# Macaron transformer block: routed-expert FFN, softmax attention, routed-expert FFN

A Trainium2 kernel in raw Bass, and a series of changes to it. Each change is traced through the code, then its result is given.

The kernel takes 2048 tokens of width 128 in four chunks of 512 and runs a gated mixture of 64 experts, then full softmax attention, then the experts again, each with a residual into `x`. In each expert pass a chunk makes 33 units: TensorE forms `hid`, ScalarE applies Silu, Vector multiplies by the gates, ScalarE and Vector or GpSimd split the result into high and low parts, and TensorE accumulates the down product in `yacc`. Products are formed from high and low parts in three matmuls. Four single PSUM banks serve several uses in turn: `bank[0]` and `bank[1]` hold `yacc` and `ob`, `bank[2]` and `bank[3]` are `mp`, `mq` and `tb`, and `bank[1]` and `bank[3]` also take gates, `bank[1]` some weights and `bank[0]` the last chunk's projection. All order between engines comes from explicit semaphores; `link` also makes Vector or GpSimd wait for its own instruction.

## The inputs

The reference program's inputs, by name, type and shape:

~~~text
L0_attn_x: float32 [1, 2048, 128]
L0_attn_Wq: float32 [128, 128]
L0_attn_Wk: float32 [128, 128]
L0_attn_Wv: float32 [128, 128]
L0_ffn_centroids: float32 [64, 128]
L0_ffn_expert_biases: float32 [64]
L0_ffn_Ws_up: float32 [128, 64]
L0_ffn_Ws_down: float32 [64, 128]
L0_ffn_W_up: float32 [64, 128, 64]
L0_ffn_W_down: float32 [64, 64, 128]
~~~

## The kernel

This version passes the check below. Parts that the changes do not touch are left out, as marked.

~~~python
import itertools
from contextlib import ExitStack
import concourse.bass as bass
from concourse import mybir
F32 = mybir.dt.float32
F32R = mybir.dt.float32r
ALU = mybir.AluOpType
ACT = mybir.ActivationFunctionType
AX = mybir.AxisListType.X
P = 128
CH = 512
TPC = CH // P
EPS = 1e-5
TOP = 8
LAG = 4
NG, NGP = 3, 5
NH = 4
NB = 6
EARLY = 4
STORE = 30
GT = 2
PRE = 8
LEAD = 2
T_XT, T_AFF = 12, 13
SHARE = (0, 0, 1, 7)
LOWEST = -3.4e38
TINY = 1e-15
def macaron_kernel(nc, x_d, wup_d, wdn_d, wsup_d, wsdn_d, cent_d, bias_d, wq_d, wk_d, wv_d, gates_d, out_d):
    T, D = x_d.shape
    E = cent_d.shape[1]
    F = wsup_d.shape[1]
    assert D == P and 2 * F == P and 2 * E == P and T % CH == 0
    NT = T // P
    NCH = T // CH
    PAIRS = E // 2
    UNITS = PAIRS + 1
    NQ = NT // GT
    GW = GT * P
    KB = T // CH
    NORM = 1.0 / float(D) ** 0.5
    NR = 4
    WP = 8
    PW = E * F // WP
    x_v = x_d.rearrange("(t p) d -> p t d", p=P)
    out_v = out_d.rearrange("(t p) d -> p t d", p=P)
    with ExitStack() as ctx:
        def sb(name, shape, dt=F32, stack=ctx):
            return stack.enter_context(nc.sbuf_tensor(name, shape, dt))
        def sem(name):
            return ctx.enter_context(nc.semaphore(name))
# ... lines 51 to 63 left out
        v = [sb("v_hi", [P, NT, D], F32R), sb("v_lo", [P, NT, D], F32R)]
        SM = E + F + 2 * D
        small = [sb("small_hi", [P, SM], F32R), sb("small_lo", [P, SM], F32R)]
        wsdn = [sb("wsdn_hi", [F, D], F32R), sb("wsdn_lo", [F, D], F32R)]
        bias = sb("bias", [P, E])
        mhalf = sb("mhalf", [P, TPC])
        cen = [s[:, 0:E] for s in small]
        wsup = [s[:, E:E + F] for s in small]
        wv, wqk = ([s[:, E + F + i * D:E + F + (i + 1) * D] for s in small] for i in range(2))
        LOADED = E + F + D
        cwT = sb("cwT", [P, CH], F32R)
        stat = sb("stat", [P, 2, TPC, 6])
        mv = sb("mv", [P, 2, TPC, 2])
# ... lines 77 to 110 left out
        bank = [ctx.enter_context(nc.psum_tensor(f"bank{i}", [P, CH], F32)) for i in range(4)]
        lrow = ctx.enter_context(nc.psum_tensor("lrow", [P, 4 * CH], F32))
        hid = [lrow[:, i * CH:(i + 1) * CH] for i in range(NH)]
        gate = [bank[3][:, :], bank[1][:, :]]
        yacc = [bank[0], bank[1]]
        mp, mq = bank[2], bank[3]
        tb, ob = [bank[2], bank[3]], [bank[0], bank[1]]
        s_x = [sem(f"x_in{c}") for c in range(NCH)]
        s_small, s_bias = sem("small_in"), sem("bias_in")
        s_raw = [sem(f"raw_in{i}") for i in range(NR)]
        s_out = sem("out_stored")
        s_pool = sem("pool_step")
        s_id, s_spread = sem("ident_made"), sem("spread_made")
        s_wh, s_wl = sem("small_hi_made"), sem("small_lo_made")
# ... lines 125 to 146 left out
        def chunk(parts, c):
            return [a[:, c * CH:(c + 1) * CH] for a in parts]
        def proj_bank(c):
            return bank[0][:, :] if c == NCH - 1 else mq[:, :]
        def values(c, h):
            return v[h][:, c * TPC:(c + 1) * TPC, :]
        def early_unit(u, n):
            return n % NCH == 0 and 1 <= u <= EARLY
        def nth_gated(u, n):
            return n * PAIRS + u
        def nth_spread(u, n):
            return n // NCH * EARLY + u - 1
        def landed(u, n):
            slot, last = (nth_gated(u, n) - 1) % NB, nth_gated(u, n) - 1
            return sum(not early_unit(w % PAIRS + 1, w // PAIRS) for w in range(slot, last + 1, NB))
        def slot_of(u, n):
            return (nth_gated(u, n) - 1) % NB
        def on_pool(u):
            return u % 3 != 0
        def lows(U, pool):
            units = [u for u in range(UNITS) if on_pool(u) == pool]
            return U // UNITS * len(units) + sum(u <= U % UNITS for u in units)
        def wait_low(eng, U):
            pool = on_pool(U % UNITS)
            eng.wait_ge(s_glop if pool else s_glo, lows(U, pool))
        def flat(t):
            return t[:, :, :].rearrange("p t d -> p (t d)")
        def gated_at(U):
            if on_pool(U % UNITS):
                return gated[:, (lows(U, True) - 1) % NG, :]
            return hid[U % NH]
        def low_part(eng, U):
            m = P if U % UNITS else F
            eng.wait_ge(s_ghi, U + 1)
            return eng.tensor_tensor(gpart[1][0:m, U % NGP, :], gated_at(U)[0:m, :],
                                     gpart[0][0:m, U % NGP, :].bitcast(F32), ALU.subtract)
# ... lines 183 to 187 left out
        def piece(k, part):
            w = (wup[part], flat(wdn[part]))[k % 2]
            return w[:, (k // 2) * PW:(k // 2 + 1) * PW]
        block = ctx.enter_context(nc.Block())
        @block.sync
        def _(sp):
            def load_x(c):
                sp.dma_start(x[:, c * TPC:(c + 1) * TPC, :], x_v[:, c * TPC:(c + 1) * TPC, :]).then_inc(s_x[c], 16)
            load_x(0)
            for src, lo, n in ((cent_d, 0, E), (wsup_d, E, F), (wv_d, E + F, D),
                               (wq_d, LOADED, D), (wk_d, LOADED + D, D)):
                sp.dma_start(raws[:, lo:lo + n], src).then_inc(s_small, 16)
            sp.dma_start(rawd[:, :], wsdn_d).then_inc(s_small, 16)
            sp.dma_start(bias[:, :], bias_d.partition_broadcast(P)).then_inc(s_bias, 16)
            def load_piece(k):
                if k >= NR:
                    sp.wait_ge(s_w, k - NR + 1)
                src = (wup_d, wdn_d)[k % 2][:, (k // 2) * PW:(k // 2 + 1) * PW]
                sp.dma_start(raw[:, k % NR, :], src).then_inc(s_raw[k % NR], 16)
            for k in range(PRE + NR):
                if NR <= k < NR + NCH - 1:
                    load_x(k - NR + 1)
                load_piece(k)
            def store_gates(n):
                sp.wait_ge(s_gates, n + 1)
                sp.dma_start(gates_d[n], gates[:, :]).then_inc(s_gout, 16)
            pieces = iter(range(PRE + NR, 2 * WP))
            for n in range(2 * NCH):
                if n % NCH == 0:
                    store_gates(n)
                sp.wait_ge(s_gout, 16 * (n + 1))
                for u in range(1, UNITS):
                    if early_unit(u, n):
                        continue
                    w = nth_gated(u, n)
                    if n == 0 and w > NB + EARLY:
                        for k in itertools.islice(pieces, 1):
                            load_piece(k)
                    if u == STORE and n % NCH != NCH - 1:
                        store_gates(n + 1)
                    if w > NB:
                        sp.wait_ge(s_gated, w - NB)
                    for e in range(2):
                        sp.dma_start(wide[e * F:(e + 1) * F, slot_of(u, n), :],
                                     gates_d[n, 2 * u - 2 + e, :].partition_broadcast(F)
                                     ).then_inc(s_wide[slot_of(u, n)], 16)
            for c in range(NCH):
                sp.wait_ge(e_x, NCH + c + 1)
                sp.dma_start(out_v[:, c * TPC:(c + 1) * TPC, :], x[:, c * TPC:(c + 1) * TPC, :]).then_inc(s_out, 16)
            sp.wait_ge(s_out, 16 * NCH)
        @block.gpsimd
        def _(pool):
            steps = [0]
            def link(ins):
                steps[0] += 1
                ins.then_inc(s_pool, 1)
                pool.wait_ge(s_pool, steps[0])
            def rstd(k, n, stats, done):
                pool.wait_ge(stats, n + 1)
                ve, y = (rs[:, k, i, :] for i in range(2))
                link(nc.gpsimd.tensor_scalar(ve, mv[:, k, :, 1], EPS, None, ALU.add))
                nc.gpsimd.tensor_tensor(y, ve, mhalf[:, :], ALU.pow).then_inc(done, 1)
            def piece_lo(k):
                pool.wait_ge(s_whi, k + 1)
                nc.gpsimd.tensor_tensor(piece(k, 1), raw[:, k % NR, :], piece(k, 0).bitcast(F32), ALU.subtract).then_inc(s_w, 1)
            def weights(n):
                pool.wait_ge(p_sil, n + 1)
                pool.wait_ge(p_top, n + 1)
                link(nc.gpsimd.tensor_tensor(rec[:, :, :], rec[:, :, :], sil[:, :, :], ALU.mult))
                nc.gpsimd.tensor_tensor(rec[:, :, :], rec[:, :, :], rest[:, :, :], ALU.mult).then_inc(p_w, 1)
            def normed_weights(n):
                pool.wait_ge(p_inv, n + 1)
                inv = wsum[:, 1, :].unsqueeze(2).to_broadcast([P, TPC, E])
                nc.gpsimd.tensor_tensor(cw2[:, :, 0:E], rec[:, :, :], inv, ALU.mult).then_inc(p_cw, 1)
            def value_parts(c):
                pool.wait_ge(e_xn, TPC * (c + 1))
                nc.gpsimd.tensor_copy(values(c, 0), xn2[:, :, :]).then_inc(e_vhi, 1)
                pool.wait_ge(e_vhi, c + 1)
                nc.gpsimd.tensor_tensor(values(c, 1), xn2[:, :, :], values(c, 0).bitcast(F32), ALU.subtract).then_inc(e_v, 1)
            link(nc.gpsimd.memset(ident[:, :], 0.0))
            nc.gpsimd.affine_select(out=ident[:, :], in_=ident[:, :], compare_op=ALU.not_equal, fill=1.0,
                                    base=0, pattern=[[-1, P]], channel_multiplier=1).then_inc(s_id, 1)
            link(nc.gpsimd.memset(mhalf[:, :], -0.5))
            for f in range(2):
                for c in range(NCH):
                    n = f * NCH + c
                    if c == 0:
                        rstd(0, n, p_st, p_rs)
                    if n == 0:
                        for k in range(PRE):
                            piece_lo(k)
                    for u in range(UNITS):
                        if on_pool(u):
                            low_part(nc.gpsimd, n * UNITS + u).then_inc(s_glop, 1)
                        if n == 0 and u % 2 == 0 and PRE + u // 2 < 2 * WP:
                            piece_lo(PRE + u // 2)
                        if c + 1 < NCH:
                            if u == 3:
                                rstd(0, n + 1, p_st, p_rs)
                            if u == 18:
                                weights(n + 1)
                            if u == 21:
                                normed_weights(n + 1)
                        if f == 0 and c and u == 14:
                            rstd(1, c - 1, e_st, e_rs)
                        if f == 0 and c and u == 18:
                            value_parts(c - 1)
                if f == 0:
                    rstd(1, NCH - 1, e_st, e_rs)
                    value_parts(NCH - 1)
        @block.scalar
        def _(act):
            def silu_unit(u, n):
                U = n * UNITS + u
                m = P if u else F
                act.wait_ge(s_hid, U + 1)
                dst = hid[U % NH]
                if early_unit(u, n):
                    if nth_gated(u, n) > NB:
                        act.wait_ge(s_gated, nth_gated(u, n) - NB)
                    dst = wide[:, slot_of(u, n), :]
                nc.scalar.activation(dst[0:m, :], hid[U % NH][0:m, :], ACT.Silu).then_inc(s_silu, 1)
            def hi_unit(u, n):
                U = n * UNITS + u
                m = P if u else F
                if u:
                    act.wait_ge(s_gated, nth_gated(u, n))
                else:
                    act.wait_ge(s_silu, U + 1)
                if U >= NGP:
                    act.wait_ge(s_down, U - NGP + 1)
                nc.scalar.copy(gpart[0][0:m, U % NGP, :], gated_at(U)[0:m, :]).then_inc(s_ghi, 1)
            def pro_hi(n):
                act.wait_ge(p_xT, n + 1)
                nc.scalar.copy(xnT[n // NCH][0][:, n % 2, :], mp[:, :]).then_inc(p_hi, 1)
            def pro_sil(n):
                act.wait_ge(p_affs, n + 1)
                nc.scalar.activation(sil[:, :, :], aff[n // NCH][:, :, :], ACT.Silu).then_inc(p_sil, 1)
            def pro_cwT(n):
                act.wait_ge(p_cwT, n + 1)
                if n % NCH == 0:
                    nc.scalar.copy(cwT[:, :], mp[:, :]).then_inc(p_cwr, 1)
                if n:
                    act.wait_ge(s_gout, 16 * n)
                nc.scalar.copy(gates[:, :], mp[0:E, :]).then_inc(s_gates, 1)
            def epi_y(n):
                act.wait_ge(s_down, (n + 1) * UNITS)
                if n:
                    act.wait_ge(e_yT, n)
                nc.scalar.mul(yT[:, :], yacc[n % 2][:, :], 0.5).then_inc(e_y, 1)
            def epi_hi(c):
                act.wait_ge(e_xT, c + 1)
                nc.scalar.copy(chunk(kT, c)[0], mq[:, :]).then_inc(e_hi, 1)
            def epi_proj_hi(c):
                act.wait_ge(e_pr, c + 1)
                nc.scalar.copy(chunk(qT, c)[0], proj_bank(c)).then_inc(e_prhi, 1)
            def turned_hi():
                act.wait_ge(w_T, 1)
                nc.scalar.copy(qT[0][:, 0:2 * D], bank[1][:, 0:2 * D]).then_inc(w_hi, 1)
            def qk_hi():
                act.wait_ge(w_A, 1)
                nc.scalar.copy(wqk[0], bank[1][:, 2 * D:3 * D]).then_inc(w_Ahi, 1)
            def piece_hi(k):
                act.wait_ge(s_raw[k % NR], 16 * (k // NR + 1))
                nc.scalar.copy(piece(k, 0), raw[:, k % NR, :]).then_inc(s_whi, 1)
            def make_sel():
                cols = spread[:, 0:2 * EARLY].bitcast(F32).rearrange("p (i e) -> p i e", e=2)
                nc.scalar.copy(sel[:, :, :, :], cols.unsqueeze(3).to_broadcast([P, EARLY, 2, F])).then_inc(s_sel, 1)
            act.wait_ge(s_small, 16 * 6)
            nc.scalar.copy(small[0][:, 0:LOADED], raws[:, 0:LOADED]).then_inc(s_wh, 1)
            nc.scalar.copy(wsdn[0][:, :], rawd[:, :]).then_inc(s_wh, 1)
            act.wait_ge(s_spread, 1)
            make_sel()
            for f in range(2):
                for c in range(NCH):
# ... lines 363 to 376 left out
                    for u in range(UNITS):
# ... lines 378 to 391 left out
                            if u == 5:
                                epi_y(n - 1)
                            if f == 0 and u == 21:
                                epi_hi(c - 1)
                            if f == 0 and u == 25:
                                epi_proj_hi(c - 1)
                        if n == 0 and u == 10:
                            qk_hi()
                    if c == NCH - 1:
                        hi_unit(UNITS - 1, n)
                        epi_y(n)
                        if f == 0:
                            epi_hi(c)
                if f == 0:
                    def exp_bank(t, j):
                        if j == 0:
                            act.wait_ge(a_mx, t + 1)
                        if t:
                            act.wait_ge(a_t, KB * (t - 1) + j + 1)
                        nc.scalar.activation(prow[:, j * CH:(j + 1) * CH], lrow[:, j * CH:(j + 1) * CH], ACT.Exp,
                                             bias=nmax[:, t % 2:t % 2 + 1], accum_out=psums[:, t, j:j + 1]).then_inc(a_exp, 1)
                    def turn_hi(t, q):
                        act.wait_ge(a_t, 4 * t + q + 1)
                        if t // GT >= 2 and t % GT == 0 and q == 0:
                            act.wait_ge(a_o, t // GT - 1)
                        nc.scalar.copy(pT[0][:, t // GT % 2, 4 * q:4 * q + 4, t % GT * P:(t % GT + 1) * P],
                                       tb[q % 2][:, :].rearrange("p (k n) -> p k n", n=P)).then_inc(a_thi, 1)
                    def o_copy(g):
                        act.wait_ge(a_o, g + 1)
                        if g:
                            act.wait_ge(a_oT, g)
                        nc.scalar.copy(oT[0][:, :], ob[g % 2][:, 0:GW]).then_inc(a_oc, 1)
                    for t in range(NT):
                        if t == T_XT:
                            pro_hi(NCH)
                        exp_bank(t, 0)
                        exp_bank(t, 1)
                        turn_hi(t, 0)
                        if t % GT == 0 and t // GT >= 2:
                            o_copy(t // GT - 2)
                        exp_bank(t, 2)
                        turn_hi(t, 1)
                        exp_bank(t, 3)
                        turn_hi(t, 2)
                        turn_hi(t, 3)
                        if t == 0:
                            epi_proj_hi(NCH - 1)
                    pro_sil(NCH)
                    o_copy(NQ - 2)
                    make_sel()
                    o_copy(NQ - 1)
                    for u in range(LEAD):
                        silu_unit(u, NCH)
                    pro_cwT(NCH)
        @block.vector
        def _(dve):
            steps = [0]
            def link(ins):
                steps[0] += 1
                ins.then_inc(s_dve, 1)
                dve.wait_ge(s_dve, steps[0])
            def gate_unit(u, n):
                U = n * UNITS + u
                if u == 0:
                    return
                dve.wait_ge(s_silu, U + 1)
                if on_pool(u) and lows(U, True) > NG:
                    dve.wait_ge(s_glop, lows(U, True) - NG)
                g = wide[:, slot_of(u, n), :]
                if early_unit(u, n):
                    dve.wait_ge(s_gate, nth_spread(u, n) + 1)
                    a, b = g, gate[(u + 1) % 2]
                else:
                    dve.wait_ge(s_wide[slot_of(u, n)], 32 * landed(u, n))
                    a, b = hid[U % NH], g
                nc.vector.tensor_tensor(gated_at(U), a, b, ALU.mult).then_inc(s_gated, 1)
            def lo_unit(u, n):
                if not on_pool(u):
                    low_part(nc.vector, n * UNITS + u).then_inc(s_glo, 1)
            def raw_stats(k, c, tiles):
                for i in tiles:
                    ins = nc.vector.bn_stats(stat[:, k, i, :], x[:, c * TPC + i, :])
                return ins
            def stats(k, c, done, tiles=range(TPC)):
                link(raw_stats(k, c, tiles))
                for i in range(TPC):
                    ins = nc.vector.bn_aggr(mv[:, k, i, :], stat[:, k, i, :])
                ins.then_inc(done, 1)
            def normed(k, n, c, dst, ready, done, tiles=range(TPC)):
                if 0 in tiles:
                    dve.wait_ge(ready, n + 1)
                    ve, y, t, r = (rs[:, k, i, :] for i in range(4))
                    link(nc.vector.tensor_tensor(t, y, ve, ALU.mult))
                    link(nc.vector.scalar_tensor_tensor(out=t, in0=t, scalar=-0.5, in1=y, op0=ALU.mult, op1=ALU.mult))
                    link(nc.vector.scalar_tensor_tensor(out=r, in0=t, scalar=1.5, in1=y, op0=ALU.add, op1=ALU.mult))
                for i in tiles:
                    nc.vector.tensor_scalar(dst[:, i, :], x[:, c * TPC + i, :], mv[:, k, i, 0:1],
                                            rs[:, k, 3, i:i + 1], ALU.subtract, ALU.mult).then_inc(done, 1)
            def pro_lo(n):
                dve.wait_ge(p_hi, n + 1)
                hi, lo = (a[:, n % 2, :] for a in xnT[n // NCH])
                nc.vector.tensor_tensor(lo, mp[:, :], hi.bitcast(F32), ALU.subtract).then_inc(p_lo, 1)
            def bc(ap):
                return ap.unsqueeze(1).to_broadcast([P, TPC, E])
            def pro_aff(n, step):
                f = n // NCH
                ps = mp[:, 0:TPC * E].rearrange("p (t e) -> p t e", e=E)
                if step == 0:
                    dve.wait_ge(p_aff, n + 1)
                    link(nc.vector.tensor_scalar(rec[:, :, :], ps, 0.0, 2 * TINY, ALU.is_ge, ALU.mult))
                    nc.vector.scalar_tensor_tensor(out=aff[f][:, :, :], in0=ps, scalar=TINY, in1=rec[:, :, :],
                                                   op0=ALU.subtract, op1=ALU.add).then_inc(p_affs, 1)
                else:
                    nc.vector.tensor_tensor(biased[f][:, :, :], ps, bc(bias[:, :]), ALU.add).then_inc(p_bias, 1)
            def pro_top(n, step):
                b = biased[n // NCH]
                if step == 0:
                    dve.wait_ge(p_affs, n + 1)
                    nc.vector.reciprocal(rec[:, :, :], aff[n // NCH][:, :, :])
                if step == 1:
                    dve.wait_ge(p_bias, n + 1)
                    for i in range(TPC):
                        ins = nc.vector.max(top[:, i, :], b[:, i, :])
                    ins.then_inc(p_max, 1)
                if step == 2:
                    dve.wait_ge(p_max, n + 1)
                    for i in range(TPC):
                        ins = nc.vector.match_replace(rest[:, i, :], top[:, i, :], b[:, i, :], LOWEST)
                    link(ins)
                    nc.vector.tensor_tensor(rest[:, :, :], rest[:, :, :], b[:, :, :], ALU.not_equal).then_inc(p_top, 1)
            def first_weights(n):
                dve.wait_ge(p_sil, n + 1)
                dve.wait_ge(p_top, n + 1)
                link(nc.vector.tensor_tensor(rec[:, :, :], rec[:, :, :], sil[:, :, :], ALU.mult))
                nc.vector.tensor_tensor(rec[:, :, :], rec[:, :, :], rest[:, :, :], ALU.mult).then_inc(p_w, 1)
                pro_sum(n)
                dve.wait_ge(p_inv, n + 1)
                inv = wsum[:, 1, :].unsqueeze(2).to_broadcast([P, TPC, E])
                nc.vector.tensor_tensor(rest[:, :, :].bitcast(F32R), rec[:, :, :], inv, ALU.mult)
                link(nc.vector.tensor_tensor(cw2[:, :, 0:E], rec[:, :, :], inv, ALU.mult))
                nc.vector.tensor_tensor(cw2[:, :, E:2 * E], cw2[:, :, 0:E], rest[:, :, :], ALU.subtract).then_inc(p_cw, 1)
            def pro_sum(n):
                dve.wait_ge(p_w, n + 1)
                link(nc.vector.tensor_reduce(wsum[:, 0, :], rec[:, :, :], AX, ALU.add))
                link(nc.vector.tensor_scalar(wsum[:, 0, :], wsum[:, 0, :], 1e-8, None, ALU.add))
                nc.vector.reciprocal(wsum[:, 1, :], wsum[:, 0, :]).then_inc(p_inv, 1)
            def epi_x(n, c):
                dve.wait_ge(e_yT, n + 1)
                nc.vector.tensor_tensor(x[:, c * TPC:(c + 1) * TPC, :], x[:, c * TPC:(c + 1) * TPC, :],
                                        mq[:, :].rearrange("p (t d) -> p t d", d=D), ALU.add).then_inc(e_x, 1)
            def epi_lo(c):
                dve.wait_ge(e_hi, c + 1)
                hi, lo = chunk(kT, c)
                nc.vector.tensor_tensor(lo, mq[:, :], hi.bitcast(F32), ALU.subtract).then_inc(e_lo, 1)
            def epi_proj_lo(c):
                dve.wait_ge(e_prhi, c + 1)
                hi, lo = chunk(qT, c)
                nc.vector.tensor_tensor(lo, proj_bank(c), hi.bitcast(F32), ALU.subtract).then_inc(e_prlo, 1)
            def turned_lo():
                dve.wait_ge(w_hi, 1)
                nc.vector.tensor_tensor(qT[1][:, 0:2 * D], bank[1][:, 0:2 * D], qT[0][:, 0:2 * D].bitcast(F32), ALU.subtract).then_inc(w_lo, 1)
            def qk_lo():
                dve.wait_ge(w_Ahi, 1)
                nc.vector.tensor_tensor(wqk[1], bank[1][:, 2 * D:3 * D], wqk[0].bitcast(F32), ALU.subtract).then_inc(w_Alo, 1)
            def epi_stats(c):
                dve.wait_ge(e_x, c + 1)
                stats(1, c, e_st)
            def max_bank(t, j):
                dve.wait_ge(a_l, KB * t + j + 1)
                return nc.vector.reduce_max(pmax[:, j:j + 1], lrow[:, j * CH:(j + 1) * CH], AX)
            def row_max(t):
                if t >= 2:
                    dve.wait_ge(a_exp, KB * (t - 1))
                nc.vector.tensor_reduce(nmax[:, t % 2:t % 2 + 1], pmax[:, :], AX, ALU.max, negate=True).then_inc(a_mx, 1)
            dve.wait_ge(s_x[0], 16)
            stats(0, 0, p_st)
            dve.wait_ge(s_id, 1)
            nc.vector.tensor_tensor(spread[:, :], ident[:, 0:E], ident[:, E:2 * E], ALU.add).then_inc(s_spread, 1)
            for f in range(2):
                for c in range(NCH):
                    n = f * NCH + c
                    if c == 0:
                        if f == 0:
                            normed(0, n, 0, xn[f], p_rs, p_xn)
                            dve.wait_ge(s_wh, 2)
                            for parts, whole, n_in in ((small, raws, LOADED), (wsdn, rawd, D)):
                                nc.vector.tensor_tensor(parts[1][:, 0:n_in], whole[:, 0:n_in], parts[0][:, 0:n_in].bitcast(F32),
                                                        ALU.subtract).then_inc(s_wl, 1)
                            dve.wait_ge(s_bias, 16)
                            pro_lo(n)
                            pro_aff(n, 0)
                            pro_aff(n, 1)
                            for step in range(3):
                                pro_top(n, step)
                            first_weights(n)
                    for u in range(UNITS):
                        gate_unit(u, n)
                        if n == 0 and u == 1:
                            turned_lo()
                        if u or c:
                            lo_unit(*((u - 1, n) if u else (UNITS - 1, n - 1)))
                        if c + 1 < NCH:
                            if u == 0:
                                if f == 0:
                                    dve.wait_ge(s_x[c + 1], 16)
# ... lines 597 to 617 left out
                        if c:
                            if u == 9:
                                epi_x(n - 1, c - 1)
                            if f == 0:
                                if u == 10:
                                    epi_stats(c - 1)
                                if u == 16:
                                    if c > 1:
                                        dve.wait_ge(e_v, c - 1)
                                    normed(1, c - 1, c - 1, xn2, e_rs, e_xn, (0, 1))
                                if u == 17:
                                    normed(1, c - 1, c - 1, xn2, e_rs, e_xn, (2, 3))
                                if u == 21:
                                    epi_lo(c - 1)
                                if u == 25:
                                    epi_proj_lo(c - 1)
                        if n == 0 and u == 11:
                            qk_lo()
                    if c == NCH - 1:
                        lo_unit(UNITS - 1, n)
                        epi_x(n, c)
                        if f == 0:
                            epi_stats(c)
                            max_bank(0, 0)
                            max_bank(0, 1)
                            dve.wait_ge(e_v, c)
                            normed(1, c, c, xn2, e_rs, e_xn)
                            max_bank(0, 2)
                            epi_lo(c)
                            link(max_bank(0, KB - 1))
                            row_max(0)
                if f == 0:
                    def turn_lo(t, q):
                        if t == 0 and q == 0:
                            dve.wait_ge(e_v, NCH)
                        dve.wait_ge(a_thi, 4 * t + q + 1)
                        at = (slice(None), t // GT % 2, slice(4 * q, 4 * q + 4), slice(t % GT * P, (t % GT + 1) * P))
                        nc.vector.tensor_tensor(pT[1][at], tb[q % 2][:, :].rearrange("p (k n) -> p k n", n=P),
                                                pT[0][at].bitcast(F32), ALU.subtract).then_inc(a_tlo, 1)
                    def inverse(g):
                        link(nc.vector.tensor_reduce(pinv[:, g % 2, :, 0], psums[:, GT * g:GT * (g + 1), :], AX, ALU.add))
                        link(nc.vector.reciprocal(pinv[:, g % 2, :, 1], pinv[:, g % 2, :, 0]))
                        link(nc.vector.tensor_scalar(pinv[:, g % 2, :, 0], pinv[:, g % 2, :, 1], NORM, None, ALU.mult))
                    def lo_o(g):
                        dve.wait_ge(a_oc, g + 1)
                        if g:
                            dve.wait_ge(a_oT, g)
                        nc.vector.tensor_tensor(oT[1][:, :], ob[g % 2][:, 0:GW], oT[0][:, :].bitcast(F32), ALU.subtract).then_inc(a_ol, 1)
                    def add_o(g):
                        dve.wait_ge(a_oT, g + 1)
                        inverse(g)
                        for i in range(GT):
                            ins = nc.vector.scalar_tensor_tensor(
                                out=x[:, GT * g + i, :], in0=ob[g % 2][:, GW + i * P:GW + (i + 1) * P],
                                scalar=pinv[:, g % 2, i, 0:1], in1=x[:, GT * g + i, :], op0=ALU.mult, op1=ALU.add)
                        ins.then_inc(a_x, 1)
                    for t in range(NT):
                        if t == T_XT:
                            normed(0, NCH, 0, xn[1], p_rs, p_xn)
                        for j in range(KB):
                            if t and j < KB - 1:
                                turn_lo(t - 1, j)
                                max_bank(t, j)
                                if t % GT == 1 and t // GT >= 2 and j == 0:
                                    lo_o(t // GT - 2)
                        if t:
                            link(max_bank(t, KB - 1))
                            row_max(t)
                            turn_lo(t - 1, KB - 1)
                        if t == 1:
                            epi_proj_lo(NCH - 1)
                        if t % GT == 1 and t // GT >= 2:
                            add_o(t // GT - 2)
                        if t == T_XT - 2:
                            stats(0, 0, p_st)
                        if t == T_XT:
                            pro_lo(NCH)
# ... lines 695 to 710 left out
        def _(pe):
            def product(out, a, b):
                nc.tensor.matmul(out, a[0], b[1], start=True, stop=False)
                nc.tensor.matmul(out, a[1], b[0], start=False, stop=False)
                return nc.tensor.matmul(out, a[0], b[0], start=False, stop=True)
            def up(u, n):
                U = n * UNITS + u
# ... lines 718 to 721 left out
                w = [a[:, (u - 1) * P:u * P] for a in wup] if u else wsup
                product(hid[U % NH][0:P if u else F, :], w, [a[:, n % 2, :] for a in xnT[n // NCH]]).then_inc(s_hid, 1)
            def spread_gate(u, n):
                if early_unit(u, n):
                    if u > 2:
                        pe.wait_ge(s_gated, nth_gated(u - 2, n))
                    if u == 1:
                        pe.wait_ge(s_sel, n // NCH + 1)
                        if n:
                            pe.wait_ge(a_tlo, 4 * NT)
                    if u == 2:
                        pe.wait_ge(*((a_x, NQ) if n else (w_lo, 1)))
                    one = sel[:, u - 1, :, :].rearrange("p e f -> p (e f)")
                    nc.tensor.matmul(gate[(u + 1) % 2], one, cwT[:, :], start=True, stop=True).then_inc(s_gate, 1)
            def down(u, n):
                U = n * UNITS + u
                m = P if u else F
                if n == 0 and u and (u - 1) % (PAIRS // WP) == 0:
                    pe.wait_ge(s_w, 2 * ((u - 1) // (PAIRS // WP)) + 2)
                if u == 0 and n == 1:
                    pe.wait_ge(w_Alo, 1)
                if u == 0 and n % NCH >= 2:
                    pe.wait_ge(e_y, n - 1)
                wait_low(pe, U)
                w = [a[:, u - 1, :] for a in wdn] if u else [a[:, :] for a in wsdn]
                g = [a[0:m, U % NGP, :] for a in gpart]
                y = yacc[n % 2][:, :]
                nc.tensor.matmul(y, w[0], g[1], start=(u == 0), stop=False)
                nc.tensor.matmul(y, w[1], g[0], start=False, stop=False)
                nc.tensor.matmul(y, w[0], g[0], start=False, stop=(u == UNITS - 1)).then_inc(s_down, 1)
            def turn(src, ps, done):
                for i in range(TPC):
                    ins = nc.tensor.transpose(ps[:, i * P:(i + 1) * P], src[:, i * P:(i + 1) * P], ident[:, :])
                ins.then_inc(done, 1)
            def turn_tiles(src, ps, ready, n, done):
                for i in range(TPC):
# ... lines 758 to 760 left out
            def pro_xT(n):
                if n:
                    pe.wait_ge(s_gates, n)
                turn_tiles(xn[n // NCH], mp, p_xn, n, p_xT)
            def pro_aff(n):
                pe.wait_ge(p_lo, n + 1)
                for i in range(TPC):
                    ins = product(mp[:, i * E:(i + 1) * E], [a[:, n % 2, i * P:(i + 1) * P] for a in xnT[n // NCH]], cen)
                ins.then_inc(p_aff, 1)
            def pro_cw(n):
                pe.wait_ge(p_cw, n + 1)
                if n % NCH == 0:
                    turn(flat(cw2), mp, p_cwT)
                else:
                    for i in range(TPC):
                        ins = nc.tensor.transpose(mp[0:E, i * P:(i + 1) * P], cw2[:, i, 0:E], ident[:, :])
                    ins.then_inc(p_cwT, 1)
            def epi_yT(n):
                pe.wait_ge(e_y, n + 1)
                if 0 < n < NCH:
                    pe.wait_ge(e_prlo, n)
                elif n == 0:
                    pe.wait_ge(s_gated, EARLY)
                else:
                    pe.wait_ge(e_x, n)
                turn(yT, mq, e_yT)
            def epi_xT(c):
                turn_tiles(xn2, mq, e_xn, c, e_xT)
            def epi_proj(c):
                pe.wait_ge(e_lo, c + 1)
                product(proj_bank(c), wqk, chunk(kT, c)).then_inc(e_pr, 1)
            def turn_weights():
                for i in range(2):
                    ins = nc.tensor.transpose(bank[1][:, i * D:(i + 1) * D], raws[:, LOADED + i * D:LOADED + (i + 1) * D], ident[:, :])
                ins.then_inc(w_T, 1)
            def qk_weights():
                pe.wait_ge(s_gated, EARLY)
                product(bank[1][:, 2 * D:3 * D], wqT, wkT).then_inc(w_A, 1)
            def logits(t, j):
                if t:
                    pe.wait_ge(a_exp, KB * (t - 1) + j + 1)
                product(lrow[:, j * CH:(j + 1) * CH], [a[:, t * P:(t + 1) * P] for a in qT],
                        [a[:, j * CH:(j + 1) * CH] for a in kT]).then_inc(a_l, 1)
            pe.wait_ge(s_id, 1)
            for f in range(2):
                for c in range(NCH):
# ... lines 807 to 817 left out
                    for u in range(UNITS):
# ... lines 819 to 834 left out
                                epi_yT(n - 1)
                            if f == 0:
                                if u == 20:
                                    epi_xT(c - 1)
                                if u == 24:
                                    epi_proj(c - 1)
                        if n == 0 and u == 8:
                            qk_weights()
                    if c == NCH - 1:
                        for u in range(UNITS - LAG, UNITS):
                            down(u, n)
                        if f == 0:
                            pe.wait_ge(e_prlo, 1)
                            pe.wait_ge(e_lo, c)
                            logits(0, 0)
                            logits(0, 1)
                        epi_yT(n)
                        if f == 0:
                            logits(0, 2)
                            epi_xT(c)
                            pe.wait_ge(e_lo, c + 1)
                            logits(0, KB - 1)
                            epi_proj(c)
                if f == 0:
                    def turn_p(t, q):
                        pe.wait_ge(a_exp, KB * t + q + 1)
                        if 4 * t + q >= 2:
                            pe.wait_ge(a_tlo, 4 * t + q - 1)
                        if q == 0 and t == T_XT:
                            pe.wait_ge(p_lo, NCH + 1)
                        if q == 0 and t == T_AFF:
                            pe.wait_ge(p_bias, NCH + 1)
                        turn(prow[:, q * CH:(q + 1) * CH], tb[q % 2], a_t)
                    def weigh(g, ks):
                        for k in ks:
                            if k == 0 and g == 0:
                                pe.wait_ge(e_prlo, NCH)
                                pe.wait_ge(e_v, NCH)
                            if k == 0 and g >= 2:
                                pe.wait_ge(a_x, g - 1)
                            if k % 4 == 0:
                                pe.wait_ge(a_tlo, 4 * (GT * g + GT - 1) + k // 4 + 1)
# ... lines 877 to 881 left out
                            if k == NT - 1:
                                ins.then_inc(a_o, 1)
                    def turn_o(g):
                        pe.wait_ge(a_ol, g + 1)
                        for i in range(GT):
                            ins = product(ob[g % 2][:, GW + i * D:GW + (i + 1) * D],
                                          [a[:, i * P:(i + 1) * P] for a in oT], wv)
                        ins.then_inc(a_oT, 1)
                    pe.wait_ge(e_prlo, NCH - 1)
                    half = NT // GT
                    for t in range(NT):
                        g = t // GT
                        at = t % GT * half
                        for j, n_k in enumerate(SHARE):
                            if t:
                                turn_p(t - 1, j)
                                logits(t, j)
                            if j == KB - 1:
                                if t % GT == 1 and g >= 2:
                                    turn_o(g - 2)
                                if t == T_XT:
                                    pe.wait_ge(a_tlo, 4 * (t - 1) + 3)
                                    pro_xT(NCH)
                                if t == T_AFF:
                                    pe.wait_ge(a_tlo, 4 * (t - 1) + 3)
# ... lines 907 to 919 left out
def kernel(L0_attn_x, L0_attn_Wq, L0_attn_Wk, L0_attn_Wv, L0_ffn_centroids, L0_ffn_expert_biases,
# ... lines 921 to 942 left out
    args = [nc.dram_tensor("in_" + n, a.shape, mybir.dt.from_np(a.dtype), kind="ExternalInput").ap() for n, a in arrays.items()]
    gates = nc.dram_tensor("gates_dram", (2 * (b * s // CH), e, CH), F32, kind="Internal").ap()
    out = nc.dram_tensor("out_dram", (b * s, d), F32, kind="ExternalOutput").ap()
# ... lines 946 to 949 left out
~~~

## The check

Each version is built for the chip and then run in the instruction-level simulator with its race detector on. The run must end, and the outputs must be finite and agree with the reference within bounds. A version can fail by a data race (a PSUM bank conflict among them), a semaphore race, a deadlock, NaN or inf, wrong values, a read of memory that it has not written, or a refusal by the build. The simulator fills memory that was never written with NaN and refuses most reads of bytes that still belong to an earlier tile.

## Change 1, to the kernel above

~~~diff
--- before.py
+++ after.py
@@ -777,10 +777,10 @@
                     ins.then_inc(p_cwT, 1)
             def epi_yT(n):
                 pe.wait_ge(e_y, n + 1)
-                if 0 < n < NCH:
+                if n == 0:
+                    pe.wait_ge(w_Alo, 1)
+                elif n < NCH:
                     pe.wait_ge(e_prlo, n)
-                elif n == 0:
-                    pe.wait_ge(s_gated, EARLY)
                 else:
                     pe.wait_ge(e_x, n)
                 turn(yT, mq, e_yT)
~~~

The change makes `epi_yT(0)` wait for `w_Alo` at 1 instead of `s_gated` at `EARLY` before it transposes into `mq`. Two things are to be checked: whether `w_Alo` at 1 implies that `gate_unit` has finished its reads of `bank[3]` for the early units, and whether `qk_lo` can raise `w_Alo` without work that TensorE issues after `epi_yT(0)`.

`gate` is `bank[3]` then `bank[1]`, and `gate[(u + 1) % 2]` gives units 1 and 3 `bank[3]`, which is also `mq`. `gate_unit` returns at unit 0, so the multiplications of units 1 to 4 make the first four increments of `s_gated`. `qk_weights` waits for `s_gated` at `EARLY`, 4, before its product raises `w_A`. `qk_hi` waits for `w_A`, `qk_lo` waits for `w_Ahi`, and `qk_lo` makes the only increment of `w_Alo`. Hence `w_Alo` at 1 stands behind both reads of `bank[3]`.

`epi_yT(0)` is the call `epi_yT(n - 1)` with `n` equal to 1. `qk_weights` is issued at `n == 0`, `u == 8`, `qk_hi` at `u == 10` and `qk_lo` at `u == 11`. Ahead of `qk_lo`, `gate_unit(11, 0)` needs `s_silu` at 12, hence `s_hid` at 12, hence `up(11, 0)`, a product of chunk 0. The first Vector wait on `e_yT` is `epi_x(0, 0)` in trip `n` 1, and ScalarE's is `epi_y(1)`, both later. The wait closes no circle.

Verdict: it passes the check.

Result: the version passed the check.

## Change 2, on top of change 1

~~~diff
--- before.py
+++ after.py
@@ -343,10 +343,10 @@
                 nc.scalar.copy(chunk(qT, c)[0], proj_bank(c)).then_inc(e_prhi, 1)
             def turned_hi():
                 act.wait_ge(w_T, 1)
-                nc.scalar.copy(qT[0][:, 0:2 * D], bank[1][:, 0:2 * D]).then_inc(w_hi, 1)
+                nc.scalar.copy(qT[0][:, 0:2 * D], mq[:, 0:2 * D]).then_inc(w_hi, 1)
             def qk_hi():
                 act.wait_ge(w_A, 1)
-                nc.scalar.copy(wqk[0], bank[1][:, 2 * D:3 * D]).then_inc(w_Ahi, 1)
+                nc.scalar.copy(wqk[0], mq[:, 2 * D:3 * D]).then_inc(w_Ahi, 1)
             def piece_hi(k):
                 act.wait_ge(s_raw[k % NR], 16 * (k // NR + 1))
                 nc.scalar.copy(piece(k, 0), raw[:, k % NR, :]).then_inc(s_whi, 1)
@@ -395,7 +395,7 @@
                                 epi_hi(c - 1)
                             if f == 0 and u == 25:
                                 epi_proj_hi(c - 1)
-                        if n == 0 and u == 10:
+                        if n == 0 and u == 6:
                             qk_hi()
                     if c == NCH - 1:
                         hi_unit(UNITS - 1, n)
@@ -549,10 +549,10 @@
                 nc.vector.tensor_tensor(lo, proj_bank(c), hi.bitcast(F32), ALU.subtract).then_inc(e_prlo, 1)
             def turned_lo():
                 dve.wait_ge(w_hi, 1)
-                nc.vector.tensor_tensor(qT[1][:, 0:2 * D], bank[1][:, 0:2 * D], qT[0][:, 0:2 * D].bitcast(F32), ALU.subtract).then_inc(w_lo, 1)
+                nc.vector.tensor_tensor(qT[1][:, 0:2 * D], mq[:, 0:2 * D], qT[0][:, 0:2 * D].bitcast(F32), ALU.subtract).then_inc(w_lo, 1)
             def qk_lo():
                 dve.wait_ge(w_Ahi, 1)
-                nc.vector.tensor_tensor(wqk[1], bank[1][:, 2 * D:3 * D], wqk[0].bitcast(F32), ALU.subtract).then_inc(w_Alo, 1)
+                nc.vector.tensor_tensor(wqk[1], mq[:, 2 * D:3 * D], wqk[0].bitcast(F32), ALU.subtract).then_inc(w_Alo, 1)
             def epi_stats(c):
                 dve.wait_ge(e_x, c + 1)
                 stats(1, c, e_st)
@@ -584,10 +584,9 @@
                             for step in range(3):
                                 pro_top(n, step)
                             first_weights(n)
+                            turned_lo()
                     for u in range(UNITS):
                         gate_unit(u, n)
-                        if n == 0 and u == 1:
-                            turned_lo()
                         if u or c:
                             lo_unit(*((u - 1, n) if u else (UNITS - 1, n - 1)))
                         if c + 1 < NCH:
@@ -631,7 +630,7 @@
                                     epi_lo(c - 1)
                                 if u == 25:
                                     epi_proj_lo(c - 1)
-                        if n == 0 and u == 11:
+                        if n == 0 and u == 7:
                             qk_lo()
                     if c == NCH - 1:
                         lo_unit(UNITS - 1, n)
@@ -678,7 +677,7 @@
                             if t and j < KB - 1:
                                 turn_lo(t - 1, j)
                                 max_bank(t, j)
-                                if t % GT == 1 and t // GT >= 2 and j == 0:
+                                if t % GT == 0 and t // GT >= 2 and j == 1:
                                     lo_o(t // GT - 2)
                         if t:
                             link(max_bank(t, KB - 1))
@@ -729,8 +728,8 @@
                         pe.wait_ge(s_sel, n // NCH + 1)
                         if n:
                             pe.wait_ge(a_tlo, 4 * NT)
-                    if u == 2:
-                        pe.wait_ge(*((a_x, NQ) if n else (w_lo, 1)))
+                    if u == 2 and n:
+                        pe.wait_ge(a_x, NQ)
                     one = sel[:, u - 1, :, :].rearrange("p e f -> p (e f)")
                     nc.tensor.matmul(gate[(u + 1) % 2], one, cwT[:, :], start=True, stop=True).then_inc(s_gate, 1)
             def down(u, n):
@@ -738,8 +737,6 @@
                 m = P if u else F
                 if n == 0 and u and (u - 1) % (PAIRS // WP) == 0:
                     pe.wait_ge(s_w, 2 * ((u - 1) // (PAIRS // WP)) + 2)
-                if u == 0 and n == 1:
-                    pe.wait_ge(w_Alo, 1)
                 if u == 0 and n % NCH >= 2:
                     pe.wait_ge(e_y, n - 1)
                 wait_low(pe, U)
@@ -791,11 +788,11 @@
                 product(proj_bank(c), wqk, chunk(kT, c)).then_inc(e_pr, 1)
             def turn_weights():
                 for i in range(2):
-                    ins = nc.tensor.transpose(bank[1][:, i * D:(i + 1) * D], raws[:, LOADED + i * D:LOADED + (i + 1) * D], ident[:, :])
+                    ins = nc.tensor.transpose(mq[:, i * D:(i + 1) * D], raws[:, LOADED + i * D:LOADED + (i + 1) * D], ident[:, :])
                 ins.then_inc(w_T, 1)
             def qk_weights():
-                pe.wait_ge(s_gated, EARLY)
-                product(bank[1][:, 2 * D:3 * D], wqT, wkT).then_inc(w_A, 1)
+                pe.wait_ge(w_lo, 1)
+                product(mq[:, 2 * D:3 * D], wqT, wkT).then_inc(w_A, 1)
             def logits(t, j):
                 if t:
                     pe.wait_ge(a_exp, KB * (t - 1) + j + 1)
@@ -838,7 +835,7 @@
                                     epi_xT(c - 1)
                                 if u == 24:
                                     epi_proj(c - 1)
-                        if n == 0 and u == 8:
+                        if n == 0 and u == 5:
                             qk_weights()
                     if c == NCH - 1:
                         for u in range(UNITS - LAG, UNITS):
~~~

The change moves the `turn_weights` and `qk_weights` results from `bank[1]` to `mq`, shifts their readers earlier, drops or replaces several waits, and moves `lo_o` to even `t` at `j == 1`. Two things are to be checked: whether each write of `bank[3]` follows the last read of what it replaces, and whether `a_oc` can reach `lo_o`'s count without a later `row_max`.

In `first_weights` the last instruction raises `p_cw`, and `turned_lo`, now reading `mq[:, 0:2 * D]`, is the next Vector instruction. `mq` and `gate[0]` are both `bank[3]`. `spread_gate(1, 0)` writes all 512 columns of `gate[0]`; it waits for `s_sel` at 1, and its `cwT` comes through `pro_cw`, which waits for `p_cw`. Both stop short of `turned_lo`. The `w_lo` wait at `u == 2` is gone, and the one in `qk_weights` comes at `u == 5`. By then `down(0, 0)`, `LAG = 4` trips behind, has needed `lo_unit(0, 0)`, which follows `gate_unit(1, 0)` and its wait for `s_gate` at 1. TensorE's write of `bank[3]` and Vector's read are unordered: a race.

`lo_o(0)` now stands at `t == 4`, `j == 1` and waits for `a_oc` at 1. `o_copy(0)` follows `exp_bank(4, 0)`, which waits for `a_mx` at 5, raised by `row_max(4)`. Vector issues that after `lo_o(0)`, a circle. The bank race belongs to chunk 0, ahead of attention, and is met first.

Verdict: it fails with a data race.

Result: the version failed with a data race.

~~~text
PsumBankConflict: PSUM bank conflict (core 0): PE WRITE(bank3) and the earlier DVE READ(bank3) both use PSUM bank 3, partitions 0-31, and nothing orders them: the earlier instruction is DVE instruction #41 and engine PE is only synchronized with DVE instructions through #40. Two engines may not access one 2048-byte PSUM bank within the same 32-partition quadrant at the same time, reads included and whether or not their bytes overlap (here partitions 0-127 on DVE and 0-127 on PE): the bank is one single-ported RAM per partition and the hardware does not arbitrate. On trn2 the NEFF runs to completion and NRT reports TRAINIUM_NC_ERROR_TYPE_PSUM_COLLISION (NRT_EXEC_COMPLETED_WITH_ERR, code 1004), a colliding read can return corrupted data and a colliding Activation or DVE write is mostly dropped; measured for every pairing of a PE write, an Activation read or write and a DVE read or write in one block, clean across quadrants and across banks. Order the two with a semaphore wait, or put them on different banks. (neuron-cc's scheduler fences such pairs, in a pass concourse does not run; Tile serializes the accesses to each PSUM bank.)
[cut]
~~~

## Change 3, to the kernel above

~~~diff
--- before.py
+++ after.py
@@ -67,6 +67,7 @@
         wsdn = [sb("wsdn_hi", [F, D], F32R), sb("wsdn_lo", [F, D], F32R)]
         bias = sb("bias", [P, E])
         mhalf = sb("mhalf", [P, TPC])
+        eps = sb("eps", [P, 6])
         cen = [s[:, 0:E] for s in small]
         wsup = [s[:, E:E + F] for s in small]
         wv, wqk = ([s[:, E + F + i * D:E + F + (i + 1) * D] for s in small] for i in range(2))
@@ -115,6 +116,7 @@
         yacc = [bank[0], bank[1]]
         mp, mq = bank[2], bank[3]
         tb, ob = [bank[2], bank[3]], [bank[0], bank[1]]
+        s_eps = sem("eps_made")
         s_x = [sem(f"x_in{c}") for c in range(NCH)]
         s_small, s_bias = sem("small_in"), sem("bias_in")
         s_raw = [sem(f"raw_in{i}") for i in range(NR)]
@@ -264,6 +266,7 @@
                 nc.gpsimd.tensor_copy(values(c, 0), xn2[:, :, :]).then_inc(e_vhi, 1)
                 pool.wait_ge(e_vhi, c + 1)
                 nc.gpsimd.tensor_tensor(values(c, 1), xn2[:, :, :], values(c, 0).bitcast(F32), ALU.subtract).then_inc(e_v, 1)
+            nc.gpsimd.memset(eps[:, 0:1], EPS).then_inc(s_eps, 1)
             link(nc.gpsimd.memset(ident[:, :], 0.0))
             nc.gpsimd.affine_select(out=ident[:, :], in_=ident[:, :], compare_op=ALU.not_equal, fill=1.0,
                                     base=0, pattern=[[-1, P]], channel_multiplier=1).then_inc(s_id, 1)
@@ -293,7 +296,6 @@
                         if f == 0 and c and u == 18:
                             value_parts(c - 1)
                 if f == 0:
-                    rstd(1, NCH - 1, e_st, e_rs)
                     value_parts(NCH - 1)
         @block.scalar
         def _(act):
@@ -335,6 +337,12 @@
                 if n:
                     act.wait_ge(e_yT, n)
                 nc.scalar.mul(yT[:, :], yacc[n % 2][:, :], 0.5).then_inc(e_y, 1)
+            def last_rms():
+                act.wait_ge(s_eps, 1)
+                nc.scalar.activation(eps[:, 4:5], eps[:, 0:1], ACT.Sqrt)
+                act.wait_ge(e_st, NCH)
+                nc.scalar.activation(rs[:, 1, 0, :], mv[:, 1, :, 1], ACT.Sqrt, bias=eps[:, 0:1]).then_inc(e_rs, 1)
+                nc.scalar.activation(eps[:, 5:6], eps[:, 0:1], ACT.Exp)
             def epi_hi(c):
                 act.wait_ge(e_xT, c + 1)
                 nc.scalar.copy(chunk(kT, c)[0], mq[:, :]).then_inc(e_hi, 1)
@@ -401,6 +409,7 @@
                         hi_unit(UNITS - 1, n)
                         epi_y(n)
                         if f == 0:
+                            last_rms()
                             epi_hi(c)
                 if f == 0:
                     def exp_bank(t, j):
@@ -487,6 +496,12 @@
                 for i in tiles:
                     nc.vector.tensor_scalar(dst[:, i, :], x[:, c * TPC + i, :], mv[:, k, i, 0:1],
                                             rs[:, k, 3, i:i + 1], ALU.subtract, ALU.mult).then_inc(done, 1)
+            def last_normed():
+                dve.wait_ge(e_rs, NCH)
+                link(nc.vector.reciprocal(rs[:, 1, 3, :], rs[:, 1, 0, :]))
+                for i in range(TPC):
+                    nc.vector.tensor_scalar(xn2[:, i, :], x[:, NT - TPC + i, :], mv[:, 1, i, 0:1],
+                                            rs[:, 1, 3, i:i + 1], ALU.subtract, ALU.mult).then_inc(e_xn, 1)
             def pro_lo(n):
                 dve.wait_ge(p_hi, n + 1)
                 hi, lo = (a[:, n % 2, :] for a in xnT[n // NCH])
@@ -639,9 +654,9 @@
                         if f == 0:
                             epi_stats(c)
                             max_bank(0, 0)
+                            dve.wait_ge(e_v, c)
+                            last_normed()
                             max_bank(0, 1)
-                            dve.wait_ge(e_v, c)
-                            normed(1, c, c, xn2, e_rs, e_xn)
                             max_bank(0, 2)
                             epi_lo(c)
                             link(max_bank(0, KB - 1))
@@ -678,14 +693,14 @@
                             if t and j < KB - 1:
                                 turn_lo(t - 1, j)
                                 max_bank(t, j)
+                                if t == 2 and j == 0:
+                                    epi_proj_lo(NCH - 1)
                                 if t % GT == 1 and t // GT >= 2 and j == 0:
                                     lo_o(t // GT - 2)
                         if t:
                             link(max_bank(t, KB - 1))
                             row_max(t)
                             turn_lo(t - 1, KB - 1)
-                        if t == 1:
-                            epi_proj_lo(NCH - 1)
                         if t % GT == 1 and t // GT >= 2:
                             add_o(t // GT - 2)
                         if t == T_XT - 2:
@@ -796,6 +811,10 @@
             def qk_weights():
                 pe.wait_ge(s_gated, EARLY)
                 product(bank[1][:, 2 * D:3 * D], wqT, wkT).then_inc(w_A, 1)
+            def keep_warm(times):
+                for _ in range(times):
+                    nc.tensor.matmul(bank[0][:, 0:GW], ident[:, :], ident[:, :].unsqueeze(1).to_broadcast([P, GW // P, P]),
+                                     start=True, stop=True)
             def logits(t, j):
                 if t:
                     pe.wait_ge(a_exp, KB * (t - 1) + j + 1)
@@ -847,14 +866,16 @@
                             pe.wait_ge(e_prlo, 1)
                             pe.wait_ge(e_lo, c)
                             logits(0, 0)
-                            logits(0, 1)
                         epi_yT(n)
                         if f == 0:
+                            logits(0, 1)
                             logits(0, 2)
+                            keep_warm(4)
                             epi_xT(c)
+                            keep_warm(2)
                             pe.wait_ge(e_lo, c + 1)
                             logits(0, KB - 1)
-                            epi_proj(c)
+                            keep_warm(3)
                 if f == 0:
                     def turn_p(t, q):
                         pe.wait_ge(a_exp, KB * t + q + 1)
@@ -897,6 +918,8 @@
                                 turn_p(t - 1, j)
                                 logits(t, j)
                             if j == KB - 1:
+                                if t == 1:
+                                    epi_proj(NCH - 1)
                                 if t % GT == 1 and g >= 2:
                                     turn_o(g - 2)
                                 if t == T_XT:
~~~

The change computes the last chunk's normalisation through `last_rms` and `last_normed`, adds `keep_warm` matmuls, and defers the last `epi_proj` into the attention loop and the last `epi_proj_lo` from `t == 1` to `t == 2`. Two things are to be checked: whether `bank[0]` holds nothing still needed whenever `keep_warm` or the deferred `epi_proj` writes it, and whether `e_rs` at `NCH` means that `last_rms` has written `rs` for `last_normed`.

`bank[0]` is `yacc[0]`, `proj_bank(3)` and `ob[0]`. Its last sum is chunk 2's, read by `epi_y(2)`; `keep_warm(4)` stands behind `epi_yT(3)`, which waits for `e_y` at 4. Nothing reads the nine warm products. `epi_proj(3)` follows on TensorE with `start=True`, and PSUM writes land in issue order by the Trainium skill (PSUM — Partial Sum Buffer). `epi_proj_hi` waits for `e_pr` at 4, `epi_proj_lo` for `e_prhi` at 4, and group 0 of `weigh` for `e_prlo` at 4. ScalarE blocks after `turn_hi(0, 3)`, yet `turn_p` and `logits` ahead of `epi_proj(3)` in the attention loop ask for no more than `a_exp` at 4 and `a_tlo` at 2, both fed by earlier ScalarE work, and its own wait for `e_lo` at 4 was met before `logits(0, KB - 1)`. Vector needs `logits(2, 0)` ahead of the moved `epi_proj_lo`; `SHARE` gives `weigh` no `k` before `j == 2`, so TensorE has issued it by then.

GpSimd's `rstd(1, c - 1, e_st, e_rs)` runs for `c` 1 to 3, so `e_rs` reaches 4 only with `last_rms`. That waits for `e_st` at 4: `epi_stats(3)` has filled `mv`, and chunk 2's `normed`, earlier on Vector, has read `rs`. `last_normed` takes the reciprocal of that root under `link`, and its four products bring `e_xn` to 16.

Verdict: it passes the check.

Result: the version passed the check.
